# A change to a kernel

A Trainium2 kernel in raw Bass. Each change is traced through the code before it is run; then its result is given, and at the end why.

## The inputs

From the reference program:

~~~python
kernel_name = 'mk_seq_preln_d1_jaxref_r4_6e9f82'
~~~

The reference program's inputs, by name, type and shape:

~~~text
L0_attn_u: float32 [4, 2048, 256]
L0_attn_W_in: float32 [1024, 256]
L0_attn_b_in: float32 [1024]
L0_attn_W_x: float32 [48, 512]
L0_attn_b_x: float32 [48]
L0_attn_W_dt: float32 [512, 16]
L0_attn_b_dt: float32 [512]
L0_attn_A_log: float32 [512, 16]
L0_attn_D: float32 [512]
L0_attn_W_out: float32 [256, 512]
L0_attn_b_out: float32 [256]
L0_ffn_Wg: float32 [4, 256]
L0_ffn_bg: float32 [4]
L0_ffn_Wi: float32 [1024, 256]
L0_ffn_Wo: float32 [256, 1024]
L0_ffn_A: float32 [4, 4, 256]
L0_ffn_B: float32 [4, 1024, 4]
~~~

## The kernel

This version passes the check below. Parts that the changes do not touch are left out, as marked.

~~~python
from contextlib import ExitStack
import concourse.bass as bass
from concourse import mybir
F32 = mybir.dt.float32
F32R = mybir.dt.float32r
ALU = mybir.AluOpType
ACT = mybir.ActivationFunctionType
AX = mybir.AxisListType.X
P = 128
BATCH, SEQ, D = 4, 2048, 256
DI, NS, RANK = 512, 16, 16
FF, NE, LR = 1024, 4, 4
T = 512
NC = BATCH * SEQ // T
TT = T // P
KD = D // P
M = DI // P
J = P // 32
KG = NS // 4
STEPS = M * KG
UNITS = STEPS * J
NF = FF // P
NP = 2 * TT
EPS = 1e-5
BIG = 1e18
PE_SIDE = [
# ... lines 27 to 43 left out
ACT_SIDE = [
# ... lines 45 to 61 left out
DVE_SIDE = [
# ... lines 63 to 79 left out
POOL_SIDE = [
# ... lines 81 to 97 left out
SP_SIDE = [
# ... lines 99 to 115 left out
BANKS = 3
POOL_STEPS = [s for s in range(STEPS) if s % 3]
V_PAIRS = [(s, h) for s in range(STEPS) for h in range(2) if h == 0 or s not in POOL_STEPS]
BANK_JOBS = "ABCDEFGHIJTK"
LAST_H = 9
LOOP_FROM, LOOP_TO = 2, NC - 2
PHASE = {"pre": 0, "main": 1, "post": 2, "late": 3}
def split_table(table):
    rows = [[[x.strip() for x in part.split(",") if x.strip()] for part in row.split("|")] for row in table]
    return [row + [[]] * (J - len(row)) for row in rows]
SIDE = {"pe": split_table(PE_SIDE), "act": split_table(ACT_SIDE), "dve": split_table(DVE_SIDE),
        "pool": split_table(POOL_SIDE), "sp": split_table(SP_SIDE)}
def bank_jobs():
    return [x for row in SIDE["pe"] for part in row for x in part if x[0] in BANK_JOBS]
def place(engine, name):
    for s, row in enumerate(SIDE[engine]):
        for j, part in enumerate(row):
            for x in part:
                if x.startswith(name):
                    return J * s + j + UNITS * PHASE[x.split()[1]]
# ... lines 136 to 150 left out
def parts_of(c):
    got = set()
    if 0 <= c < NC:
        got.add("main")
    if c + 1 < NC:
        got.add("pre")
    if 0 <= c - 1 < NC:
        got.add("post")
    if 0 <= c - 2 < NC:
        got.add("late")
    return got
BANK = assign_banks()
AHEAD = {"pre": 1, "main": 0, "post": -1, "late": -2}
PE_PHASE = {x[:2]: x.split()[1] for x in bank_jobs()}
def used(name, c, ahead):
    def count(at):
        n = 0
        for body in range(-1, at + 1):
            for x in bank_jobs():
                if x.split()[1] in parts_of(body) and BANK[x[:2]] == BANK[name]:
                    n += 1
                if body == at and x[:2] == name:
                    break
        return n
    off = ahead - AHEAD[PE_PHASE[name]]
    if isinstance(c, int):
        return count(c + off)
    first, slope = count(LOOP_FROM + off), count(LOOP_FROM + 1 + off) - count(LOOP_FROM + off)
    assert all(count(x + off) == first + (x - LOOP_FROM) * slope for x in range(LOOP_FROM, LOOP_TO))
    return c * slope + (first - LOOP_FROM * slope)
def block_program(nc, u, w_in, b_in, w_x, b_x, w_dt, b_dt, a_log, d_skip, w_out, b_out, w_ga, b_g, w_i, w_o,
                  lora_b, ident_in, nsum_in, tri_in, out):
    with ExitStack() as ctx:
        def sb(name, shape, dt=F32):
            return ctx.enter_context(nc.sbuf_tensor(name, shape, dt))
        def sem(name):
            return ctx.enter_context(nc.semaphore(name))
        bc_dram = nc.dram_tensor("bc_scratch", (2, NS, T), F32, kind="Internal").ap()
        rep_dram = nc.dram_tensor("rep_scratch", (2, M, P, T), F32, kind="Internal").ap()
        w_in_sb = sb("w_in_sb", [P, KD, 2 * DI])
        w_x_sb = sb("w_x_sb", [P, M, P])
        w_dt_st = sb("w_dt_st", [P, DI], F32R)
        w_out_sb = sb("w_out_sb", [P, M, D])
        w_ga_sb = sb("w_ga_sb", [P, KD, NE + NE * LR])
        w_i_sb = sb("w_i_sb", [P, KD, FF])
        w_o_sb = sb("w_o_sb", [P, NF, D])
        lora_st = sb("lora_st", [P, FF], F32R)
        ident = sb("ident", [P, P])
        nsum = sb("nsum", [P, 32])
        tri = sb("tri", [P, TT, NE, NE])
        b_in_sb = sb("b_in_sb", [P, 2 * M])
# ... lines 202 to 213 left out
        dt_st = sb("dt_st", [P, T], F32R)
        z_dt = sb("z_dt", [P, 2, T])
        e_dt = sb("e_dt", [P, 2, T])
        z_gate = [sb(f"z_gate{i}", [P, T]) for i in range(2)]
        e_gate = sb("e_gate", [P, T])
        gated = [sb(f"gated{i}", [P, M, T]) for i in range(2)]
        b_rep = sb("b_rep", [P, KG, T])
        c_rep = sb("c_rep", [P, KG, T])
        dt_rep = [sb(f"dt_rep{i}", [P, J, T]) for i in range(2)]
        dx_rep = [sb(f"dx_rep{i}", [P, J, T]) for i in range(2)]
# ... lines 224 to 251 left out
        eq = sb("eq", [P, TT, NE, NE])
        sel = sb("sel", [P, 2, TT, NE])
        change = sb("change", [P, TT, NE])
        own2 = sb("own2", [P, TT, NE])
        wgt = [sb(f"wgt{i}", [P, 2, TT]) for i in range(2)]
        pk = sb("pk", [P, TT, 2, 2, 2, NE * LR])
        decay = ctx.enter_context(nc.psum_tensor("decay", [P, J, T], F32))
        y_ps = ctx.enter_context(nc.psum_tensor("y_ps", [P, T], F32))
        banks = [ctx.enter_context(nc.psum_tensor(f"bank{i}", [P, 512], F32)) for i in range(BANKS)]
        filled = [sem(f"filled{i}") for i in range(BANKS)]
        freed = [sem(f"freed{i}") for i in range(BANKS)]
        (w_first, w_later, zeroed, a_ready, raw_rounded, weights_split, xin_loaded, ln1_part, ln1_root, ln1_newton, xn_ready,
         dt_hi, exp_dt, log_dt, delta_ready, dx_ready, bc_stored, rep_stored, ln1_var, ln2_var, ln1_halved,
         ln2_halved) = (sem(n) for n in (
            "w_first", "w_later", "zeroed", "a_ready", "raw_rounded", "weights_split", "xin_loaded", "ln1_part", "ln1_root",
            "ln1_newton", "xn_ready", "dt_hi", "exp_dt", "log_dt", "delta_ready", "dx_ready",
            "bc_stored", "rep_stored", "ln1_var", "ln2_var", "ln1_halved", "ln2_halved"))
        rep_loaded = [sem(f"rep_loaded{i}") for i in range(2)]
        b_loaded = [sem(f"b_loaded{k}") for k in range(KG)]
        c_loaded = [sem(f"c_loaded{k}") for k in range(KG)]
        (decay_ready, input_ready, scan_done, state_kept, prod_vector, prod_pool, nsum_done, y_read, gated_ready,
         exp_z, clamp_z, log_z, sig_ready, silu_ready) = (sem(n) for n in (
            "decay_ready", "input_ready", "scan_done", "state_kept", "prod_vector", "prod_pool", "nsum_done", "y_read",
            "gated_ready", "exp_z", "clamp_z", "log_z", "sig_ready", "silu_ready"))
        (xr_loaded, ln2_part, ln2_root, ln2_newton, x2_ready, router, router_exp, r1_ready,
         z2_ready) = (sem(n) for n in (
            "xr_loaded", "ln2_part", "ln2_root", "ln2_newton", "x2_ready", "router", "router_exp",
            "r1_ready", "z2_ready"))
        sp_turn, dve_turn, last_sums = sem("sp_turn"), sem("dve_turn"), sem("last_sums")
        mask_step, second_step, weight_step = sem("mask_step"), sem("second_step"), sem("weight_step")
        weights_ready = sem("weights_ready")
        NEWTON_STEPS = 5
        def vector_products(c, s, h):
            return len(V_PAIRS) * c + V_PAIRS.index((s, h)) + 1
        def pool_products(c, s):
            return len(POOL_STEPS) * c + POOL_STEPS.index(s) + 1
        out_stored = [sem(f"out_stored{t}") for t in range(TT)]
        block = ctx.enter_context(nc.Block())
        def at_least(eng, s, value):
            if not (isinstance(value, int) and value <= 0):
                eng.wait_ge(s, value)
        def chunk_of(c, when):
            return c + AHEAD[when]
        def is_last(q):
            return isinstance(q, int) and q == NC - 1
        def odd_of(par, when):
            return (par + {"pre": 1, "main": 0, "post": 1, "late": 0}[when]) % 2
        def wait_filled(eng, name, c, when):
            eng.wait_ge(filled[BANK[name]], used(name, c, AHEAD[when]))
            return banks[BANK[name]], freed[BANK[name]]
        def wait_read(eng, c, when, letter, numbers, own=None):
            latest = {}
            for place_, job in enumerate(bank_jobs()):
                if job[0] == letter and int(job[1]) in numbers:
                    at = (-AHEAD[job.split()[1]], place_)
                    latest[BANK[job[:2]]] = max(latest.get(BANK[job[:2]], ((-9, 0), "")), (at, job[:2]))
            for b, (_, name) in latest.items():
                if b != own:
                    eng.wait_ge(freed[b], used(name, c, AHEAD[when]))
        def sweep(eng, body):
            for c in (-1, 0, 1):
                body(c, c % BATCH, parts_of(c))
            with eng.Fori(0, (NC - 4) // BATCH) as turn:
                for off in range(BATCH):
                    body(turn * BATCH + (2 + off), (2 + off) % BATCH, parts_of(2))
            for c in (NC - 2, NC - 1, NC, NC + 1):
                body(c, c % BATCH, parts_of(c))
        def side(engine, s, j, parts):
            for job in SIDE[engine][s][j]:
                if job.split()[1] in parts:
                    yield job[0], int(job[1]), job.split()[1], job
# ... lines 323 to 329 left out
        def wait_first(eng):
            eng.wait_ge(w_first, 16 * len(first_loads))
        def wait_later(eng):
            eng.wait_ge(w_later, 16 * len(later_loads))
        @block.sync
        def _(sp):
            sp.dma_start(xin[:], u[0].rearrange("(t p) d -> p t d", p=P)).then_inc(xin_loaded, 16)
            for dst, src in first_loads:
                sp.dma_start(dst, src).then_inc(w_first, 16)
            for dst, src in later_loads:
                sp.dma_start(dst, src).then_inc(w_later, 16)
            def load_rep(c, m):
                for kind, dst in enumerate((dt_rep, dx_rep)):
                    for n in range(4):
                        sp.dma_start(dst[m % 2][32 * n:32 * n + 32, :, :],
                                     rep_dram[kind, m].rearrange("(j d) t -> d j t", j=J)).then_inc(rep_loaded[m % 2], 16)
            def load_bc(which, k):
                dst, s = ((b_rep, b_loaded), (c_rep, c_loaded))[which]
                for n in range(4):
                    sp.dma_start(dst[32 * n:32 * n + 32, k, :],
                                 bc_dram[which, 4 * k + n:4 * k + n + 1, :].to_broadcast([32, T])).then_inc(s[k], 16)
            def waits(*needs):
                for s_, at in needs:
                    at_least(sp, s_, at)
                    if not isinstance(at, int):
                        sp.sem_inc(sp_turn, 1)
            def filled_by(name, c, ahead):
                return filled[BANK[name]], used(name, c, ahead)
            def read_by(name, c, ahead):
                return freed[BANK[name]], used(name, c, ahead)
            def store_rep(c, pair):
                back = [(rep_loaded[i], 256 * c - (128 if pair == 0 else 0)) for i in range(2)]
                waits(*back, (delta_ready, 2 * c + pair + 1), (dx_ready, 2 * c + pair + 1))
                for kind, src in enumerate((e_dt, z_dt)):
                    sp.dma_start(rep_dram[kind, 2 * pair:2 * pair + 2].rearrange("m p t -> p m t"),
                                 src[:]).then_inc(rep_stored, 16)
            def chunk_rows(dram, c):
                return dram[bass.ds(c, 1)]
            def store_out(t, when, job, c, par):
                dst = chunk_rows(out, chunk_of(c, when))
                waits(read_by(f"K{t}", c, AHEAD[when]))
                sp.dma_start(dst[:, t * P:(t + 1) * P, :].rearrange("o p d -> p (o d)"),
                             x1[odd_of(par, when)][:, t, :]).then_inc(out_stored[t], 16)
            def body(c, par, parts):
                def past(m):
                    return (decay_ready, UNITS * c + KG * J * m), (input_ready, STEPS * c + KG * m)
                def multiplied(at, s):
                    if s in POOL_STEPS:
                        return (prod_vector, vector_products(at, s, 0)), (prod_pool, pool_products(at, s))
                    return ((prod_vector, vector_products(at, s, 1)),)
                for s in range(STEPS):
                    m, k = divmod(s, KG)
                    if "main" in parts and s == 0:
                        if "post" in parts:
                            waits(*multiplied(c - 1, STEPS - 1))
                        load_bc(1, KG - 1)
                    if "main" in parts and k == 1 and m + 1 < M:
                        waits(*past(m), (rep_stored, 64 * c + 32 * (2 if m >= 1 else 1)))
                        load_rep(c, m + 1)
                    if "pre" in parts and s == 2 and (not isinstance(c, int) or c + 2 < NC):
                        src = chunk_rows(u, c + 2)
                        waits(filled_by("A1", c, 1))
                        sp.dma_start(xin[:], src.rearrange("o (t p) d -> p (o t) d", p=P)).then_inc(xin_loaded, 16)
                    if "main" in parts and s == 4:
                        store_rep(c, 1)
                    for _, t, when, job in side("sp", s, 0, parts):
                        store_out(t, when, job, c, par)
                    if "pre" in parts and s == 8:
                        back = [(x[kk], 64 * (c + 1)) for kk in range(KG) for x in (b_loaded, c_loaded)]
                        waits(read_by("C0", c, 1), *back)
                        sp.dma_start(bc_dram[0], dbc[16:32, :]).then_inc(bc_stored, 16)
                        sp.dma_start(bc_dram[1], dbc[48:64, :]).then_inc(bc_stored, 16)
                    if "main" in parts and s == 11:
                        src = chunk_rows(u, c)
                        if "post" in parts:
                            waits(filled_by("G1", c, -1))
                        sp.dma_start(xr[:], src.rearrange("o (t p) d -> p (o t) d", p=P)).then_inc(xr_loaded, 16)
                    if "pre" in parts and s == 13:
                        store_rep(c + 1, 0)
                        waits((rep_stored, 64 * (c + 1) + 32), *past(M - 1))
                        load_rep(c + 1, 0)
                    if "pre" in parts and s >= 12:
                        if s == 12:
                            waits((bc_stored, 32 * (c + 2)))
                        waits((input_ready, STEPS * c + s + 1))
                        load_bc(0, s - 12)
                        if s > 12:
                            if "main" in parts:
                                waits(*multiplied(c, s - 1))
                            load_bc(1, s - 13)
            sweep(sp, body)
            for t in range(TT):
                sp.wait_ge(out_stored[t], 16 * NC)
        @block.tensor
        def _(pe):
            wait_first(pe)
            def job_pe(letter, i, when, job, c, par):
                q, odd = chunk_of(c, when), odd_of(par, when)
                if letter == "S":
                    t, half = divmod(i, 2)
# ... lines 430 to 435 left out
                ps = banks[b]
                at_least(pe, freed[b], used(job[:2], c, AHEAD[when]) - 1)
                def needs(other, *numbers):
                    wait_read(pe, c, when, other, numbers, own=b)
                if letter in "AG":
                    pe.wait_ge(xn_ready if letter == "A" else x2_ready, TT * (q + 1))
                    src = xin if letter == "A" else xr
                    for t in range(TT):
# ... lines 444 to 512 left out
            def body(c, par, parts):
                if isinstance(c, int) and c == 0:
                    wait_later(pe)
                    pe.wait_ge(weights_split, 3)
                for s in range(STEPS):
                    for job in side("pe", s, 0, parts):
                        job_pe(*job, c, par)
                    if s >= 2 and "main" in parts:
                        sum_states(c, s - 2)
                    if s < 2 and "post" in parts:
                        sum_states(c - 1, STEPS - 2 + s)
                    for job in side("pe", s, 1, parts):
                        job_pe(*job, c, par)
            sweep(pe, body)
        @block.scalar
        def _(act):
# ... lines 529 to 535 left out
            def job_act(letter, i, when, job, c, par):
                q, odd = chunk_of(c, when), odd_of(par, when)
                big = not isinstance(q, int)
                if letter == "A":
                    ps, free = wait_filled(act, job[:2], c, when)
                    nc.scalar.copy(xn_t[odd][:, i, :], ps[:]).then_inc(free, 1)
                elif letter == "B":
                    at_least(act, y_read, M * (q - 2) + i + 1 if big or q >= 2 else 0)
                    at_least(act, dx_ready, 2 * (q - 1) if big or q >= 2 else 0)
                    ps, free = wait_filled(act, job[:2], c, when)
                    nc.scalar.activation(x_t[odd][:, i, :], ps[:], ACT.Identity, bias=b_in_sb[:, i:i + 1]).then_inc(free, 1)
                elif letter == "C":
                    at_least(act, bc_stored, 32 * q)
                    ps, _ = wait_filled(act, job[:2], c, when)
                    nc.scalar.activation(dbc[:], ps[:], ACT.Identity, bias=b_x_sb[:, 0:1])
                    nc.scalar.activation(dt_st[:], ps[:], ACT.Identity, bias=b_x_sb[:, 0:1]).then_inc(dt_hi, 1)
                elif letter == "D":
                    if i % 2 == 0:
                        at_least(act, rep_stored, 64 * q + 32 * (i // 2))
                    ps, free = wait_filled(act, job[:2], c, when)
                    nc.scalar.activation(z_dt[:, i % 2, :], ps[:], ACT.Relu, bias=b_dt_sb[:, i:i + 1])
                    nc.scalar.activation(e_dt[:, i % 2, :], ps[:], ACT.Abs, bias=b_dt_sb[:, i:i + 1]).then_inc(free, 1)
                elif letter == "L":
                    wait_read(act, c, when, "D", (2 * i, 2 * i + 1))
                    nc.scalar.activation(e_dt[:], e_dt[:], ACT.Exp, scale=-1.0).then_inc(exp_dt, 1)
                elif letter == "M":
                    act.wait_ge(exp_dt, 2 * q + i + 1)
                    nc.scalar.activation(e_dt[:], e_dt[:], ACT.Ln, bias=1.0).then_inc(log_dt, 1)
                elif letter == "E":
                    at_least(act, gated_ready, M * q + i - 1)
                    ps, _ = wait_filled(act, job[:2], c, when)
                    nc.scalar.activation(z_gate[i % 2][:], ps[:], ACT.Identity, bias=b_in_sb[:, M + i:M + i + 1])
                    nc.scalar.activation(ps[:], ps[:], ACT.Exp, scale=-1.0, bias=nb_z[:, i:i + 1]).then_inc(exp_z, 1)
                elif letter == "Z":
                    act.wait_ge(clamp_z, M * q + i + 1)
                    at_least(act, silu_ready, M * q + i)
                    b = BANK[f"E{i}"]
                    nc.scalar.activation(e_gate[:], banks[b][:], ACT.Ln).then_inc(freed[b], 1)
                    wait_read(act, c, when, "E", [i])
                    nc.scalar.activation(e_gate[:], e_gate[:], ACT.Exp, scale=-1.0).then_inc(sig_ready, 1)
                elif letter == "R":
                    ve, rs, var, root = (ve1, rs1, ln1_var, ln1_root) if i == 1 else (ve2, rs2, ln2_var, ln2_root)
                    act.wait_ge(var, q + 1)
                    nc.scalar.activation(rs[:], ve[:], ACT.Ln).then_inc(root, 1)
                    act.wait_ge(root, 2 * q + 1)
                    nc.scalar.activation(rs[:], rs[:], ACT.Exp, scale=-0.5).then_inc(root, 1)
                elif letter in "OQ":
                    src, dst, rs, nt, newton, done = ((xin, xin, rs1, nt1, ln1_newton, xn_ready) if letter == "O"
                                                      else (x1[odd], xr, rs2, nt2, ln2_newton, x2_ready))
                    act.wait_ge(newton, NEWTON_STEPS * (q + 1))
                    nc.scalar.activation(dst[:, i, :], src[:, i, :], ACT.Identity, scale=rs[:, i:i + 1],
# ... lines 587 to 597 left out
                elif letter == "J":
# ... lines 599 to 601 left out
                    if (i >= 2 or not isinstance(q, int) or q >= 1) and BANK[before] != BANK[job[:2]]:
                        act.wait_ge(filled[BANK[before]], used(before, c, AHEAD[when] - (i < 2)))
                    ps, _ = wait_filled(act, job[:2], c, when)
                    nc.scalar.activation(r1[i % 2][:], ps[:], ACT.Relu, scale=wgt[odd][:, 0, i // 2:i // 2 + 1]).then_inc(r1_ready, 1)
# ... lines 606 to 610 left out
                elif letter == "T":
                    product = f"K{(i // 2 - 1) % TT}"
                    if (i >= 2 or not isinstance(q, int) or q >= 1) and BANK[product] != BANK[job[:2]]:
                        act.wait_ge(filled[BANK[product]], used(product, c, AHEAD[when] - (i < 2)))
                    ps, free = wait_filled(act, job[:2], c, when)
                    nc.scalar.copy(r_t[:, 4 * (i % 2):4 * (i % 2) + 4, :].rearrange("p f t -> p (f t)"), ps[:]).then_inc(free, 1)
            def body(c, par, parts):
                for s in range(STEPS):
                    m, k = divmod(s, KG)
                    for j in range(J):
                        if j in (0, 2) and s >= 1 and "main" in parts:
                            keep_state(c, par % BATCH, s - 1, j // 2)
                        if j in (0, 2) and s == 0 and "post" in parts:
                            keep_state(c - 1, (par - 1) % BATCH, STEPS - 1, j // 2)
                        if "main" in parts:
                            if j == 0 and k == 0:
                                act.wait_ge(rep_loaded[m % 2], 256 * c + 128 * (m // 2 + 1))
                            if j in (0, 2):
                                at_least(act, state_kept, 2 * (STEPS * c + s) - 1 + j // 2)
                            nc.scalar.activation(decay[:, j, :], dt_rep[m % 2][:, j, :], ACT.Exp,
                                                 scale=a_sb[:, J * s + j:J * s + j + 1]).then_inc(decay_ready, 1)
                        for job in side("act", s, j, parts):
                            job_act(*job, c, par)
            def keep_state(c, b, s, h):
                js = slice(2 * h, 2 * h + 2)
                if h == 1 and s in POOL_STEPS:
                    act.wait_ge(scan_done, UNITS * c + J * (s + 1))
                    last = hs[s % 4][:, js, T - 1]
                else:
                    act.wait_ge(prod_vector, vector_products(c, s, h))
                    last = decay[:, js, T - 1]
                nc.scalar.copy(state[:, b, J * s + 2 * h:J * s + 2 * h + 2], last).then_inc(state_kept, 1)
            sweep(act, body)
        @block.vector
        def _(dve):
            v = nc.vector
            v.memset(state[:], 0.0)
            for n, value in enumerate((EPS, -0.5, 1.5, -1.0)):
                last = v.memset(consts[:, n], value)
            last.then_inc(zeroed, 1)
            def split_weights(st, raw, done):
                v.tensor_copy(st[:], raw).then_inc(raw_rounded, 1)
                dve.wait_ge(raw_rounded, done)
                for lo in (32, 96):
                    last = v.tensor_tensor(st[lo:lo + 32], raw[lo:lo + 32], st[lo:lo + 32].bitcast(F32), ALU.subtract)
                last.then_inc(weights_split, 1)
            def split_lora(st, raw, done):
                for choice in range(2):
                    half = slice(64 * choice, 64 * choice + 64)
                    last = v.tensor_copy(st[half], raw[half, choice])
                last.then_inc(raw_rounded, 1)
                dve.wait_ge(raw_rounded, done)
                for choice in range(2):
                    rest = slice(64 * choice + 32, 64 * choice + 64)
                    last = v.tensor_tensor(st[rest], raw[rest, choice], st[rest].bitcast(F32), ALU.subtract)
                last.then_inc(weights_split, 1)
            def stats(i, q, src, st, mv, part):
                if i == 0:
                    for t in range(TT):
                        last = v.bn_stats(st[:, t, :], src[:, t, :])
                else:
                    dve.wait_ge(part, 2 * q + 1)
                    dve.sem_inc(dve_turn, 1)
                    for t in range(TT):
                        last = v.bn_aggr(mv[:, t, :], st[:, t, :])
                last.then_inc(part, 1)
            def job_dve(letter, i, when, job, c, par):
                q, odd = chunk_of(c, when), odd_of(par, when)
                if letter == "N":
                    if i == 0:
                        dve.wait_ge(xin_loaded, 16 * (q + 1))
                    stats(i, q, xin, st1, mv1, ln1_part)
                elif letter == "P":
                    if i == 0:
                        wait_read(dve, c, when, "F", range(TT))
                    stats(i, q, x1[odd], st2, mv2, ln2_part)
                elif letter == "C":
                    dve.wait_ge(dt_hi, q + 1)
                    b = BANK[job[:2]]
                    v.scalar_tensor_tensor(out=dt_st[64:128], in0=banks[b][64:128], scalar=b_x_sb[64:128, 0:1],
                                           in1=dt_st[64:128].bitcast(F32), op0=ALU.add,
                                           op1=ALU.subtract).then_inc(freed[b], 1)
                elif letter == "W":
                    dve.wait_ge(exp_z, M * q + i + 1)
                    b = BANK[f"E{i}"]
                    v.tensor_scalar(banks[b][:], banks[b][:], BIG, 1.0, ALU.min, ALU.add).then_inc(clamp_z, 1)
                elif letter == "Y":
                    dve.wait_ge(nsum_done, STEPS * q + KG * (i + 1))
                    v.scalar_tensor_tensor(out=gated[odd][:, i, :], in0=x_t[odd][:, i, :], scalar=d_sb[:, i:i + 1],
                                           in1=y_ps[:], op0=ALU.mult, op1=ALU.add).then_inc(y_read, 1)
                elif letter == "F":
                    if i == 0:
                        dve.wait_ge(xr_loaded, 16 * (q + 1))
                    at_least(dve, out_stored[i], 16 * (q - 1))
                    ps, free = wait_filled(dve, job[:2], c, when)
                    v.tensor_tensor(x1[odd][:, i, :], ps[:, 0:D], xr[:, i, :], ALU.add).then_inc(free, 1)
                elif letter == "K":
                    ps, free = wait_filled(dve, job[:2], c, when)
                    v.tensor_tensor(x1[odd][:, i, :], ps[:, 0:D], x1[odd][:, i, :], ALU.add).then_inc(free, 1)
                elif letter == "H":
# ... lines 711 to 713 left out
            def route(i, c, when, q):
# ... lines 715 to 724 left out
                if i == 0:
                    dve.wait_ge(filled[b], used("H0", c, AHEAD[when]))
                    v.tensor_tensor(lg[:], z[:, :, 0:NE], b_g_sb[:], ALU.add)
                    last = v.tensor_tensor(lgp, z[:, :, 0:NE], b_g_sb[:], ALU.add)
                else:
                    dve.wait_ge(mask_step, LAST_H * q + i)
                if i == 1:
                    v.tensor_reduce(mx[:], lg[:], AX, ALU.max)
# ... lines 733 to 746 left out
                elif i == 6:
                    v.tensor_tensor(own2[:], lgp, sel[:, 1], ALU.mult)
                    v.scalar_tensor_tensor(out=change[:], in0=rank, scalar=1.0, in1=sel[:, 0], op0=ALU.is_equal,
                                           op1=ALU.subtract)
                    last = v.tensor_tensor(msk[:, :, 0], low, sel[:, 0].unsqueeze(3).to_broadcast([P, TT, NE, LR]), ALU.mult)
                elif i == 7:
                    v.tensor_reduce(second, own2[:], AX, ALU.add)
                    last = v.tensor_tensor(msk[:, :, 1], low, change[:].unsqueeze(3).to_broadcast([P, TT, NE, LR]), ALU.mult)
                elif i >= 8:
                    flat = ps[:, 256:384].rearrange("p (t w) -> p t w", w=NE * LR)
                    both = [P, 2 * TT, 2, NE * LR]
                    parts_ = pk[:].rearrange("p t a b c w -> p (t a) b c w")
                    if i == 8:
                        v.tensor_tensor(lm[:, :, NE], second, mx[:], ALU.subtract).then_inc(router, 1)
                        last = v.tensor_copy(parts_[:, :, :, 0].bitcast(F32R), flat.unsqueeze(2).to_broadcast(both))
                    else:
                        last = v.tensor_tensor(parts_[:, :, :, 1], flat.unsqueeze(2).to_broadcast(both), parts_[:, :, :, 0],
                                               ALU.subtract)
                last.then_inc(freed[b] if i == LAST_H else mask_step, 1)
            def weigh_choices(i, q, odd):
                if i == 0:
                    dve.wait_ge(router_exp, q + 1)
                    v.tensor_reduce(sm[:], pexp[:, :, 0:NE], AX, ALU.add).then_inc(weight_step, 1)
                else:
                    dve.wait_ge(weight_step, q + 1)
                    v.reciprocal(wgt[odd][:, 0], sm[:]).then_inc(second_step, 1)
            def times_c(c, s, h):
                if (s, h) not in V_PAIRS:
                    return
                k, js = s % KG, slice(2 * h, 2 * h + 2)
                dve.wait_ge(scan_done, UNITS * c + J * s + 2 * h + 2)
                if s < KG and h == 0:
                    dve.wait_ge(c_loaded[k], 64 * (c + 1))
                v.tensor_tensor(hs[s % 4][:, js, :], decay[:, js, :], c_rep[:, k, :].unsqueeze(1).to_broadcast([P, 2, T]),
                                ALU.mult).then_inc(prod_vector, 1)
            def scan(c, b, s, j):
                if j == 0:
                    dve.wait_ge(input_ready, STEPS * c + s + 1)
                dve.wait_ge(decay_ready, UNITS * c + J * s + j + 1)
                kept = j >= 2 and s in POOL_STEPS
                n = J * s + j
                v.tensor_tensor_scan(hs[s % 4][:, j, :] if kept else decay[:, j, :], decay[:, j, :], hs[s % 4][:, j, :],
                                     state[:, b, n:n + 1], ALU.mult, ALU.add).then_inc(scan_done, 1)
            def body(c, par, parts):
                for s in range(STEPS):
                    if "main" not in parts and "pre" in parts and s == 2:
                        wait_first(dve)
                        split_weights(w_dt_st, hs[1][:, 0, :], 1)
                    for j in range(J):
                        if "main" in parts:
                            scan(c, par % BATCH, s, j)
                            if j == 0 and s >= 1:
                                times_c(c, s - 1, 1)
                            elif j == 2:
                                times_c(c, s, 0)
                        if j == 0 and s == 0 and "post" in parts:
                            times_c(c - 1, STEPS - 1, 1)
                        for job in side("dve", s, j, parts):
                            job_dve(*job, c, par)
                if "main" not in parts and "pre" in parts:
                    wait_later(dve)
                    v.tensor_scalar(ones[:], ident[:], 0.0, 1.0, ALU.mult, ALU.add)
                    split_weights(b_out_st, raw_b_out, 2)
                    split_lora(lora_st, raw_lora, 3)
            sweep(dve, body)
        @block.gpsimd
        def _(pool):
            wait_later(pool)
            def job_pool(letter, i, when, job, c, par):
                q, odd = chunk_of(c, when), odd_of(par, when)
                g = nc.gpsimd
                if letter == "U":
                    pool.wait_ge(delta_ready, 2 * q + i + 1)
                    g.tensor_tensor(z_dt[:], e_dt[:], x_t[odd][:, 2 * i:2 * i + 2, :], ALU.mult).then_inc(dx_ready, 1)
                elif letter == "S":
                    pool.wait_ge(sig_ready, M * q + i + 1)
                    g.tensor_tensor(z_gate[i % 2][:], z_gate[i % 2][:], e_gate[:], ALU.mult).then_inc(silu_ready, 1)
                elif letter == "G":
                    pool.wait_ge(y_read, M * q + i + 1)
                    pool.wait_ge(silu_ready, M * q + i + 1)
                    g.tensor_tensor(gated[odd][:, i, :], gated[odd][:, i, :], z_gate[i % 2][:], ALU.mult).then_inc(gated_ready, 1)
                elif letter == "R" and is_last(q):
                    wait_read(pool, c, when, "J", [i])
                    g.tensor_tensor(r1[i % 2][:], r1[i % 2][:], r2[i % 2][:], ALU.add).then_inc(last_sums, 1)
                elif letter == "A":
                    var, mv, ve, nw, part, halved = ((ln1_var, mv1, ve1, nw1, ln1_part, ln1_halved) if i == 1
                                                     else (ln2_var, mv2, ve2, nw2, ln2_part, ln2_halved))
                    pool.wait_ge(part, 2 * (q + 1))
                    g.tensor_tensor(ve[:], mv[:, :, 1], consts[:, 0], ALU.add).then_inc(var, 1)
                    g.tensor_tensor(nw[:, 4], mv[:, :, 0], consts[:, 3], ALU.mult)
                    pool.wait_ge(var, q + 1)
                    g.tensor_tensor(nw[:, 3], ve[:], consts[:, 1], ALU.mult).then_inc(halved, 1)
                elif letter == "O":
                    rs, nt, nw, root, newton, halved = ((rs1, nt1, nw1, ln1_root, ln1_newton, ln1_halved) if i == 1
                                                        else (rs2, nt2, nw2, ln2_root, ln2_newton, ln2_halved))
                    pool.wait_ge(root, 2 * (q + 1))
                    g.tensor_tensor(nw[:, 0], rs[:], rs[:], ALU.mult).then_inc(newton, 1)
                    pool.wait_ge(newton, NEWTON_STEPS * q + 1)
                    pool.wait_ge(halved, q + 1)
                    g.tensor_tensor(nw[:, 1], nw[:, 0], nw[:, 3], ALU.mult).then_inc(newton, 1)
                    pool.wait_ge(newton, NEWTON_STEPS * q + 2)
                    g.tensor_tensor(nw[:, 2], nw[:, 1], consts[:, 2], ALU.add).then_inc(newton, 1)
                    pool.wait_ge(newton, NEWTON_STEPS * q + 3)
                    g.tensor_tensor(rs[:], rs[:], nw[:, 2], ALU.mult).then_inc(newton, 1)
                    pool.wait_ge(newton, NEWTON_STEPS * q + 4)
                    g.tensor_tensor(nt[:], nw[:, 4], rs[:], ALU.mult).then_inc(newton, 1)
                elif letter == "W":
                    pool.wait_ge(second_step, q + 1)
                    g.tensor_tensor(wgt[odd][:, 1], pexp[:, :, NE], wgt[odd][:, 0], ALU.mult).then_inc(weights_ready, 1)
                elif letter == "V":
                    pool.wait_ge(log_dt, 2 * q + i + 1)
                    g.tensor_tensor(e_dt[:], e_dt[:], z_dt[:], ALU.add).then_inc(delta_ready, 1)
            def times_b(c, par, s):
                m, k = divmod(s, KG)
                if k == 0:
                    pool.wait_ge(rep_loaded[m % 2], 256 * c + 128 * (m // 2 + 1))
                if m == 0:
                    pool.wait_ge(b_loaded[k], 64 * (c + 1))
                at_least(pool, nsum_done, STEPS * c + s - 3)
                nc.gpsimd.tensor_tensor(hs[s % 4][:], dx_rep[m % 2][:], b_rep[:, k, :].unsqueeze(1).to_broadcast([P, J, T]),
                                        ALU.mult).then_inc(input_ready, 1)
            def times_c(c, s):
                if s not in POOL_STEPS:
                    return
                k = s % KG
                pool.wait_ge(scan_done, UNITS * c + J * (s + 1))
                pool.wait_ge(state_kept, 2 * (STEPS * c + s + 1))
                if s < KG:
                    pool.wait_ge(c_loaded[k], 64 * (c + 1))
                nc.gpsimd.tensor_tensor(hs[s % 4][:, 2:4, :], hs[s % 4][:, 2:4, :],
                                        c_rep[:, k, :].unsqueeze(1).to_broadcast([P, 2, T]), ALU.mult).then_inc(prod_pool, 1)
            def body(c, par, parts):
                for s in range(STEPS):
                    if "main" in parts:
                        if s + 1 < STEPS:
                            times_b(c, par, s + 1)
                        elif "pre" in parts:
                            times_b(c + 1, par, 0)
                        if s >= 1:
                            times_c(c, s - 1)
                    if s == 0 and "post" in parts:
                        times_c(c - 1, STEPS - 1)
                    for job in side("pool", s, 0, parts):
                        job_pool(*job, c, par)
                if "main" not in parts and "pre" in parts:
                    times_b(0, par, 0)
            sweep(pool, body)
def kernel(**inputs):
    import numpy as _np
# ... lines 896 to 900 left out
    def blocks(a):
        return a.reshape(-1, P, a.shape[-1]).transpose(1, 0, 2)
# ... lines 903 to 920 left out
    arrays = dict(
# ... lines 922 to 925 left out
        lora_b=lora, ident_in=_np.eye(P, dtype=f32), nsum_in=_np.tile(_np.eye(32, dtype=f32), (4, 1)), tri_in=tri)
    nc = _bacc.Bacc("TRN2", target_bir_lowering=False, num_devices=1, dynamic_dma_scratch_size=2048)
    ins, args = {}, {}
    for name, a in arrays.items():
        ins[f"in_{name}"] = _np.ascontiguousarray(a)
        args[name] = nc.dram_tensor(f"in_{name}", a.shape, _mybir.dt.from_np(a.dtype), kind="ExternalInput").ap()
    out = nc.dram_tensor("out_x", (NC, T, D), _mybir.dt.from_np(_np.dtype(f32)), kind="ExternalOutput").ap()
# ... lines 933 to 937 left out
~~~

## The check

Each version is built for the chip and then run in the instruction-level simulator with its race detector on. The run must end, and the outputs must be finite and agree with the reference within bounds. A version can fail by a data race, a semaphore race, a deadlock, NaN or inf, wrong values, a read of memory that it has not written, or a refusal by the build. The simulator fills memory that was never written with NaN and refuses most reads of bytes that still belong to an earlier tile.

## Change 1, to the kernel above

~~~diff
--- before.py
+++ after.py
@@ -266,7 +266,8 @@
             "w_first", "w_later", "zeroed", "a_ready", "raw_rounded", "weights_split", "xin_loaded", "ln1_part", "ln1_root",
             "ln1_newton", "xn_ready", "dt_hi", "exp_dt", "log_dt", "delta_ready", "dx_ready",
             "bc_stored", "rep_stored", "ln1_var", "ln2_var", "ln1_halved", "ln2_halved"))
-        rep_loaded = [sem(f"rep_loaded{i}") for i in range(2)]
+        dt_loaded = [sem(f"dt_loaded{i}") for i in range(2)]
+        dx_loaded = [sem(f"dx_loaded{i}") for i in range(2)]
         b_loaded = [sem(f"b_loaded{k}") for k in range(KG)]
         c_loaded = [sem(f"c_loaded{k}") for k in range(KG)]
         (decay_ready, input_ready, scan_done, state_kept, prod_vector, prod_pool, nsum_done, y_read, gated_ready,
@@ -339,10 +340,10 @@
             for dst, src in later_loads:
                 sp.dma_start(dst, src).then_inc(w_later, 16)
             def load_rep(c, m):
-                for kind, dst in enumerate((dt_rep, dx_rep)):
-                    for n in range(4):
-                        sp.dma_start(dst[m % 2][32 * n:32 * n + 32, :, :],
-                                     rep_dram[kind, m].rearrange("(j d) t -> d j t", j=J)).then_inc(rep_loaded[m % 2], 16)
+                for kind, dst, loaded in ((1, dx_rep, dx_loaded), (0, dt_rep, dt_loaded)):
+                    sp.dma_start(dst[m % 2][:].rearrange("(n d) j t -> n d j t", n=4),
+                                 rep_dram[kind, m].rearrange("(j d) t -> d j t", j=J).unsqueeze(0).to_broadcast(
+                                     [4, 32, J, T])).then_inc(loaded[m % 2], 16)
             def load_bc(which, k):
                 dst, s = ((b_rep, b_loaded), (c_rep, c_loaded))[which]
                 for n in range(4):
@@ -358,7 +359,7 @@
             def read_by(name, c, ahead):
                 return freed[BANK[name]], used(name, c, ahead)
             def store_rep(c, pair):
-                back = [(rep_loaded[i], 256 * c - (128 if pair == 0 else 0)) for i in range(2)]
+                back = [(loaded[i], 32 * c - (16 if pair == 0 else 0)) for loaded in (dt_loaded, dx_loaded) for i in range(2)]
                 waits(*back, (delta_ready, 2 * c + pair + 1), (dx_ready, 2 * c + pair + 1))
                 for kind, src in enumerate((e_dt, z_dt)):
                     sp.dma_start(rep_dram[kind, 2 * pair:2 * pair + 2].rearrange("m p t -> p m t"),
@@ -624,7 +625,7 @@
                             keep_state(c - 1, (par - 1) % BATCH, STEPS - 1, j // 2)
                         if "main" in parts:
                             if j == 0 and k == 0:
-                                act.wait_ge(rep_loaded[m % 2], 256 * c + 128 * (m // 2 + 1))
+                                act.wait_ge(dt_loaded[m % 2], 32 * c + 16 * (m // 2 + 1))
                             if j in (0, 2):
                                 at_least(act, state_kept, 2 * (STEPS * c + s) - 1 + j // 2)
                             nc.scalar.activation(decay[:, j, :], dt_rep[m % 2][:, j, :], ACT.Exp,
@@ -859,7 +860,7 @@
             def times_b(c, par, s):
                 m, k = divmod(s, KG)
                 if k == 0:
-                    pool.wait_ge(rep_loaded[m % 2], 256 * c + 128 * (m // 2 + 1))
+                    pool.wait_ge(dx_loaded[m % 2], 32 * c + 16 * (m // 2 + 1))
                 if m == 0:
                     pool.wait_ge(b_loaded[k], 64 * (c + 1))
                 at_least(pool, nsum_done, STEPS * c + s - 3)
~~~

### Trace

1. Hunks in order.
   - Semaphores: `rep_loaded[2]` becomes `dt_loaded[2]` and `dx_loaded[2]`.
   - `load_rep`: four DMAs per kind become one with a 4-D destination view and a broadcast source. dx is now issued before dt, and each DMA adds 16 to its own semaphore.
   - `store_rep`: two back waits become four, with new constants.
   - ScalarE body: waits on `dt_loaded`.
   - GpSimd `times_b`: waits on `dx_loaded`.
   - Buffers touched: `dt_rep[0..1]`, `dx_rep[0..1]`, `rep_dram`. No PSUM bank is touched.

2. Names. Every printed use of `rep_loaded` was in one of the five hunks, and all five are replaced. The omitted lines are not shown. Two more semaphores join the printed list, which stays below the 256 on the core, of which some are reserved. No SBUF space is added.

3. Counts. In the old code one `load_rep` made 2 × 4 DMAs of 16, which is 128, with two loads per slot per chunk, so 256 per chunk. Now each kind makes one DMA of 16 per load, so 32 per chunk.
   - c = 0: m = 0 needs `dt_loaded[0] >= 16`, m = 1 needs `dt_loaded[1] >= 16`, m = 2 needs slot 0 at 32, m = 3 needs slot 1 at 32.
   - c = 7: m = 0 needs 224 + 16 = 240, and m = 3 needs 256.
   - Slot 0 receives its loads as `load_rep(c+1, 0)` from the previous body and as m + 1 = 2. Slot 1 receives m + 1 = 1 and 3. That is 8 × 2 × 16 = 256 per slot by the end.
   The last wait equals the last total, so no wait is starved.

4. Can two loads on one semaphore be in flight and satisfy a wait early? `load_rep(c, m + 1)` first does `waits(*past(m), ...)`.
   - For m = 1, `past` needs `decay_ready >= 64c + 16` and `input_ready >= 16c + 4`.
   - The first 16 decay units come after ScalarE's `dt_loaded[0] >= 32c + 16`. The first four inputs come after GpSimd's `dx_loaded[0] >= 32c + 16`.
   So the earlier load of each kind is complete before the next one is issued. For `load_rep(c+1, 0)`, `past(3)` needs 64c + 48 and 16c + 12, which cover m = 2, the previous user of slot 0. Slot 1 across chunks: `load_rep(c, 1)` needs `past(0)`, that is 64c and 16c, which cover m = 3 of chunk c - 1. At most one load of each kind is outstanding per semaphore.

5. Overwriting the replicated buffers. The same waits order it: ScalarE is the printed reader of `dt_rep`, with `decay_ready` attached to each read, and GpSimd is the printed reader of `dx_rep`, with `input_ready` attached. Each kind is covered by its own counter, so splitting the semaphore removes no ordering that the overwrite relied on.

6. Does the store to `rep_dram` still follow the loads that read it?
   - Pair 1 in chunk c waits for 32c on all four semaphores: every load of chunk c - 1 has finished, including m = 2 and 3.
   - Pair 0 for chunk c + 1 waits for 32(c + 1) - 16: the first load of chunk c on each slot, m = 0 and m = 1, has finished, and these are the rows pair 0 rewrites.
   - For c = -1 the value is 32·0 - 16 = -16, which `at_least` skips, and no load has been made then.
   Both kinds are listed in the comprehension, so neither the dt rows nor the dx rows are missed.

7. Could pair 0's wait stall? At s = 13, loads m = 1, 2, 3 were issued at s = 1, 5, 9, before the wait. The threshold of 16 past the chunk start depends only on loads already issued. In a body with c in the loop, `waits` adds one `sp_turn` increment for each register-valued wait, so two more per call. No printed line waits on `sp_turn`. No cycle arises.

8. Reversing the kinds. dx is issued first, and both DMAs follow the same `rep_stored` wait. That wait, 64c + 32 or 64c + 64, covers both stores of a pair. dt and dx read different `rep_dram[kind]` planes, so their order carries no data.

9. Source shape. `rep_dram[kind, m]` is [128, 512]; the rearrangement gives [32, 4, 512] with steps 512, 16384, 1. `unsqueeze(0)` and the broadcast give [4, 32, 4, 512] with a leading step of 0. The destination names [4, 32, 4, 512]. Element (n, d, j, t) goes to partition 32n + d, column 512j + t, as in the four old DMAs. Every partition is written once, and only the source repeats, which the Trainium skill's page on DMA permits.

10. Is the destination operand legal? `rearrange("(n d) j t -> n d j t", n=4)` puts a 32-partition step in dim 0 and a one-partition step in dim 1. The DMA page warns that a non-leading dim stepping whole partitions builds and runs but is mis-addressed on the chip, which takes the partition from dim 0 only. Applied literally, dim 1 would step 8192 bytes within a partition and 32 steps would span 256 KiB, beyond the tensor. That is a serious hardware doubt. The check, however, is the instruction-level simulator, and the SBUF page notes that the flat reading of a pattern takes a whole-row step as a move to another partition. Under that reading the bytes of step 9 are exact. The printed lines do not settle which reading the simulator uses, nor whether a 4-D pattern is accepted by the builder.

11. Descriptor load: 4 × 32 × 4 = 512 runs of 2 KiB. The outer size 4 confines the DMA to four engines, about 128 descriptors each, far below 65,535. It is slower, but the full 16 still arrives.

12. Weighing. Counts, buffer reuse, DRAM reuse and wait order all close. The riskiest new access is the 4-D SBUF destination of step 10; in the flat reading `"(n d) j t -> n d j t"` writes the same bytes as before, and `dt_loaded` / `dx_loaded` order them. The remaining danger is a refusal of that pattern or hardware-like addressing, either of which would fail at the first load. The forecast is a pass in the simulator, with that doubt held open.

Verdict before the run: it passes the check (chance of passing: 57 in 100).

### Result

The version was refused by the build.

~~~text
AssertionError: Cannot rearrange SBTensorHandle or PSumTensorHandle across different partitions
  line 421, in _: sweep(sp, body)
  line 314, in sweep: body(c, c % BATCH, parts_of(c))
  line 411, in body: load_rep(c + 1, 0)
  line 344, in load_rep: sp.dma_start(dst[m % 2][:].rearrange("(n d) j t -> n d j t", n=4),
~~~

## Trying a fix

The builder refuses a rearrangement of an SBUF tensor that splits its partitions. Line 314 runs body with c = -1; there s = 13 reaches line 411, `load_rep(c + 1, 0)`, whose line 344 applies `rearrange("(n d) j t -> n d j t", n=4)` to `dx_rep[0]`. Step 10 left open whether the builder accepts that destination. The view was added by the change. No other printed SBUF view splits partitions. A repair must keep partitions in dim 0: four slices of 32 partitions for each kind, dx still first, each on its own semaphore. Four DMAs of 16 make 64 per load, and two loads per slot make 128 per chunk, so both consumer waits and `store_rep` need new constants. Keeping the constants would release readers after incomplete loads.

~~~diff
--- before.py
+++ after.py
@@ -342,7 +342,7 @@
             def load_rep(c, m):
                 for kind, dst, loaded in ((1, dx_rep, dx_loaded), (0, dt_rep, dt_loaded)):
-                    sp.dma_start(dst[m % 2][:].rearrange("(n d) j t -> n d j t", n=4),
-                                 rep_dram[kind, m].rearrange("(j d) t -> d j t", j=J).unsqueeze(0).to_broadcast(
-                                     [4, 32, J, T])).then_inc(loaded[m % 2], 16)
+                    for n in range(4):
+                        sp.dma_start(dst[m % 2][32 * n:32 * n + 32, :, :],
+                                     rep_dram[kind, m].rearrange("(j d) t -> d j t", j=J)).then_inc(loaded[m % 2], 16)
             def load_bc(which, k):
                 dst, s = ((b_rep, b_loaded), (c_rep, c_loaded))[which]
@@ -360,5 +360,5 @@
                 return freed[BANK[name]], used(name, c, ahead)
             def store_rep(c, pair):
-                back = [(loaded[i], 32 * c - (16 if pair == 0 else 0)) for loaded in (dt_loaded, dx_loaded) for i in range(2)]
+                back = [(loaded[i], 128 * c - (64 if pair == 0 else 0)) for loaded in (dt_loaded, dx_loaded) for i in range(2)]
                 waits(*back, (delta_ready, 2 * c + pair + 1), (dx_ready, 2 * c + pair + 1))
                 for kind, src in enumerate((e_dt, z_dt)):
@@ -626,5 +626,5 @@
                         if "main" in parts:
                             if j == 0 and k == 0:
-                                act.wait_ge(dt_loaded[m % 2], 32 * c + 16 * (m // 2 + 1))
+                                act.wait_ge(dt_loaded[m % 2], 128 * c + 64 * (m // 2 + 1))
                             if j in (0, 2):
                                 at_least(act, state_kept, 2 * (STEPS * c + s) - 1 + j // 2)
@@ -861,5 +861,5 @@
                 m, k = divmod(s, KG)
                 if k == 0:
-                    pool.wait_ge(dx_loaded[m % 2], 32 * c + 16 * (m // 2 + 1))
+                    pool.wait_ge(dx_loaded[m % 2], 128 * c + 64 * (m // 2 + 1))
                 if m == 0:
                     pool.wait_ge(b_loaded[k], 64 * (c + 1))
~~~

The destination slices are those of the passing kernel, so the refused view is gone. Each load adds 64 to its kind's semaphore; the last wait, at c = 15, is 128 * 15 + 128 = 2048, equal to the total. `past(m)` still orders later loads behind both readers, and `store_rep` waits for both kinds. The remaining risks are a use of `rep_loaded` in a left-out line and the added register-valued waits. Both look small, so a pass is likely. Chance of passing: 90 in 100.

The patched version passed the check.

The run confirms that the refused view was the fault and that the four slices build and pass with the new counts; it was not run on a chip. The patch cures the fault and adds no ordering. It gives up the single DMA per kind, while the separate semaphores and dx before dt stay. The pass bears out the forecast about `rep_loaded`, which rested on left-out lines. No hunk was tested alone.

## Why change 1 failed

The deciding rule comes from the message: the builder does not let a rearrangement of an SBUF tensor cross partitions. The Trainium skill's SBUF page states a matching rule for the operands of compute engines, that their partitions come from dim 0 alone. Its DMA page says that an SBUF-side pattern whose non-leading dim steps whole partitions builds and runs but mis-addresses; here the rearrangement itself is refused. Before the change, the range slices kept the partitions whole in dim 0.

On a chip. The build refuses this version, so no program exists and nothing reaches a chip.

The trace in hindsight. Step 10 saw the 32-partition and one-partition steps, then leaned on the flat reading: "Under that reading the bytes of step 9 are exact." It left open "whether a 4-D pattern is accepted by the builder", and step 12 still forecast a pass. The refusal came at the rearrangement, before any DMA was built from it. Step 9 also took the destination's four dims as usable before that was settled.

The printed code offered a warning. In `load_rep` and `load_bc` the passing kernel slices its SBUF destinations by partition range and makes four DMAs, while `"(j d) t -> d j t"`, which splits a dim of 128, is applied to DRAM. Together with the dim-0 rule that step 10 itself cited, this called for more weight on a failure at that view.

Step 3 took the wrong number of chunks. `NC = BATCH * SEQ // T` is 8192 / 512 = 16, so the last chunk is c = 15, not c = 7. Under the change's constants its waits would be 480 + 16 = 496 for m = 0 and 512 for m = 3, and each slot's total for one kind would be 16 × 2 × 16 = 512, not "8 × 2 × 16 = 256". The conclusion that the last wait equals the last total still holds. The per-chunk counts of step 3 and the counts of steps 4 to 7 recount correctly, but the failing version never reached them; the patched version ran with each of these load counts four times as large.

To carry over. When several DMAs into partition ranges of an SBUF tensor are merged into one, check that the SBUF view keeps dim 0 as the unsplit partitions, and that any blocking or repetition over partitions is done on the DRAM side or with separate DMAs.
